# A change to a kernel

A Trainium2 kernel in raw Bass. Each change is traced through the code before it is run; then its result is given, and at the end why.

## The inputs

The reference program's inputs, by name, type and shape:

~~~text
L0_attn_hidden_states: float32 [8, 256, 128]
L0_attn_Wq: float32 [256, 128]
L0_attn_Wk: float32 [256, 128]
L0_attn_Wv: float32 [1024, 128]
L0_attn_Wo: float32 [128, 1024]
L0_ffn_mix_kernel: float32 [3, 128]
L0_ffn_W1: float32 [9, 128, 32]
L0_ffn_b1: float32 [9, 32]
L0_ffn_W2: float32 [9, 32, 128]
L0_ffn_b2: float32 [9, 128]
L0_ffn_Wo1: float32 [128, 32]
L0_ffn_bo1: float32 [32]
L0_ffn_Wo2: float32 [32, 9]
L0_ffn_bo2: float32 [9]
L0_ffn_gamma: float32 [128]
L0_ffn_beta: float32 [128]
~~~

## The kernel

This version passes the check below. Parts that the changes do not touch are left out, as marked.

~~~python
from contextlib import ExitStack
import concourse.bass as bass
from concourse import mybir
F32 = mybir.dt.float32
BF16 = mybir.dt.bfloat16
ALU = mybir.AluOpType
ACT = mybir.ActivationFunctionType
AX = mybir.AxisListType
P = 128
NSEQ, L, D = 8, 256, 128
NT = L // P
HEADS, FEAT, HD = 16, 16, 64
GROUP = 4
NG = HEADS // GROUP
HALF = HD // 2
PATHS, DM = 9, 32
HID = PATHS * DM
SLAB = 4
KCH = (PATHS + HID) // 3
QSLOT = (0, 0, 0, 1, 1, 2)
KSLOT = (0, 1, 2, 0, 1, 0)
NSLOT = len(QSLOT)
STACK_COUNT = 16 * 2 * NSLOT
EPS_LN = 1e-5
EPS_DEN = 1e-12
LAST = NSEQ + 2
FULL = ["fxt", "v1", "th", "v3", "sc", "h0", "h1", "h2", "h3", "ht0", "ht1", "ht2", "ht3", "b0", "b1",
        "w2", "o", "axt", "ot", "q", "k", "v0", "v2"]
ENDING = ["fxt", "th", "sc", "b0", "b1", "h1", "o", "h0", "ot", "ht1", "ht0", "w2"]
FIRST = ["fxt", "th", "sc", "bias", "h0", "h1", "ht0", "ht1", "w2", "wq", "wk", "wv0", "wv1",
         "axt", "q", "k", "v0", "v2", "wo0", "wo1"]
BANK = {"fxt": 0, "v1": 1, "th": 2, "v3": 0, "sc": 1, "h0": 2, "h1": 0, "h2": 1, "h3": 2,
        "ht0": 0, "ht1": 1, "ht2": 2, "ht3": 0, "b0": 1, "b1": 2, "w2": 0, "o": 1, "axt": 2, "ot": 0,
        "q": 1, "k": 2, "v0": 0, "v2": 1,
        "wq": 1, "wk": 2, "wv0": 0, "wv1": 1, "bias": 0, "wo0": 2, "wo1": 0}
NBANK = 3
FIRST_LOOP = 2
def ends(t):
    return not isinstance(t, int) or 2 <= t < LAST
def attends(t):
    return not isinstance(t, int) or 1 <= t <= NSEQ
def prepares(t):
    return not isinstance(t, int) or t < NSEQ
def tiles(t):
    if not isinstance(t, int) or FIRST_LOOP <= t < NSEQ:
        return slice(0, SLAB)
    return slice(NT, SLAB) if t in (NSEQ, LAST) else slice(0, NT)
def scaled_on_vector(t):
    return isinstance(t, int) and (t == 0 or t >= LAST)
def tile_range(t):
    return range(tiles(t).start, tiles(t).stop)
def order(t):
    if isinstance(t, int) and t == 0:
        return FIRST
    if isinstance(t, int) and t == NSEQ + 1:
        return ENDING
    dropped = [f"{h}{j}" for h in ("h", "ht") for j in range(SLAB) if j not in tile_range(t)]
    if not ends(t):
        dropped += ["b0", "b1", "o", "ot"]
    if not attends(t):
        dropped += ["v1", "v3"]
    if not prepares(t):
        dropped += ["axt", "q", "k", "v0", "v2"]
    return [n for n in FULL if n not in dropped]
def on_bank(names, b):
    return sum(BANK[n] == b for n in names)
def fills_before_step(b, t):
    n = 0
    for u in range(FIRST_LOOP if not isinstance(t, int) else t):
        n += on_bank(order(u), b)
    return n if isinstance(t, int) else (t - FIRST_LOOP) * on_bank(FULL, b) + n
def fills_before(name, t):
    b = BANK[name]
    return b, fills_before_step(b, t) + on_bank(order(t)[:order(t).index(name)], b)
def fills_through_last_out(t):
    b = BANK["ot"]
    return b, fills_before_step(b, t) - (0 if isinstance(t, int) and t > NSEQ else 1)
def macaron(nc, x_d, wq_d, wk_d, wv_d, wo_d, mix_d, w1_d, b1_d, w2_d, b2_d, wo1_d, bo1_d, wo2_d, bo2_d,
            gamma_d, beta_d, out_d):
    with ExitStack() as ctx:
        def sb(name, shape, dt=F32):
            return ctx.enter_context(nc.sbuf_tensor(name, shape, dt))
        def ps(name, shape):
            return ctx.enter_context(nc.psum_tensor(name, shape, F32))
        def sem(name):
            return ctx.enter_context(nc.semaphore(name))
# ... lines 87 to 93 left out
        eps = sb("eps", [P, 1])
        descending = sb("descending", [P, SLAB, PATHS])
        wq_in = sb("wq_in", [P, NT, D])
        wk_in = sb("wk_in", [P, NT, D])
# ... lines 98 to 119 left out
        X = sb("X", [P, SLAB, D])
# ... lines 121 to 151 left out
        V = sb("V", [P, NT, HEADS * HD])
        A = [sb(f"A{i}", [P, 4, GROUP, P]) for i in range(2)]
        num = sb("num", [P, NG, 2, L])
# ... lines 155 to 161 left out
        S = ps("S", [P, 3, 512])
        N = ps("N", [P, 512])
        Dn = ps("Dn", [P, 512])
        G = [ps(f"G{i}", [P, 512]) for i in range(NBANK)]
        filled = [sem(f"bank{i}_filled") for i in range(NBANK)]
        emptied = [sem(f"bank{i}_emptied") for i in range(NBANK)]
        mix_loaded = sem("mix_loaded")
        ffn_loaded = sem("ffn_loaded")
# ... lines 170 to 175 left out
        ident_ready = sem("ident_ready")
        zeros_ready = sem("zeros_ready")
        const_ready = sem("const_ready")
        diag_weights_ready = sem("diag_weights_ready")
# ... lines 180 to 207 left out
        av_done = sem("av_done")
        num_ready = sem("num_ready")
# ... lines 210 to 217 left out
        def await_bank(pe, name, t=0):
            b, n = fills_before(name, t)
            if not (isinstance(n, int) and n == 0):
                pe.wait_ge(emptied[b], n)
            return G[b], filled[b]
        def await_filled(eng, name, t=0):
            b, n = fills_before(name, t)
            eng.wait_ge(filled[b], n + 1)
            return G[b], emptied[b]
        def wait_apart(eng, *waits):
            values = [v if isinstance(v, int) else eng.to_reg(v) for _, v in waits]
            eng.wait_ge(x_loaded, 16)
            for (signal, _), v in zip(waits, values):
                eng.wait_ge(signal, v)
        def by_feature(bank):
            return bank[:, 0:HEADS * FEAT].rearrange("p (c r f) -> p c f r", c=2, r=8)
        class Chain:
            def __init__(self, eng, sem, base=0):
                self.eng, self.sem, self.base, self.n = eng, sem, base, 0
            def mark(self, ins):
                ins.then_inc(self.sem, 1)
                self.n += 1
            def wait(self):
                self.eng.wait_ge(self.sem, self.base + self.n)
            def then(self, ins):
                self.mark(ins)
                self.wait()
        block = ctx.enter_context(nc.Block())
        @block.sync
        def _(sp):
            def load_x(t):
                sp.dma_start(X[:, 0:NT, :], x_d[t].rearrange("(n p) d -> p n d", p=P)).then_inc(x_loaded, 16)
# ... lines 250 to 270 left out
            for e in range(2):
                sp.dma_start(wo_in[:, e, :, :].rearrange("p g (j f) -> p (g j) f", f=HALF), wo_heads[e])\
                  .then_inc(wo_loaded, 16)
            def load_next_x(t, seq):
                wait_apart(sp, (xn_ready, t + 1), (xb_ready, t + 1))
                load_x(seq)
            def store_out(t):
                wait_apart(sp, (x_new_ready, 2 * t + 2))
                sp.dma_start(out_d[t - 3].rearrange("(n p) d -> p n d", p=P),
                             x_new[:, NT:SLAB, :]).then_inc(stored, 16)
            def restack(t):
                if not (isinstance(t, int) and t == 0):
                    wait_apart(sp, (s_filled[0], 4 * t), (s_filled[1], 4 * t))
                for part in range(3):
                    for i, (stack, slots) in enumerate(((qs, QSLOT), (ks, KSLOT))):
                        sp.wait_ge(part_ready[part], 2 * t + i + 1)
                        for j in range(NSLOT):
                            if slots[j] == part:
                                sp.dma_start(stack[FEAT * j:FEAT * (j + 1), :].rearrange("f (r x) -> f r x", r=8),
                                             parts[:, i, part, :]).then_inc(stack_loaded, 16)
# ... lines 291 to 308 left out
                             x_new[:, NT * half:NT * (half + 1), :]).then_inc(stored, 16)
            sp.wait_ge(stored, 16 * NSEQ)
            sp.wait_ge(stack_loaded, STACK_COUNT * NSEQ)
        @block.gpsimd
        def _(pool):
            link = Chain(pool, pool_step)
            def select(v, compare, fill, base, pattern, channel, signal=None):
                link.wait()
                ins = pool.affine_select(out=v, in_=v, compare_op=compare, fill=fill, base=base,
                                         pattern=pattern, channel_multiplier=channel)
                if signal is None:
                    link.mark(ins)
                else:
                    ins.then_inc(signal, 1)
            pool.memset(minus_half[:, :], -0.5)
            pool.memset(minus_one[:, :], -1.0)
            link.mark(pool.memset(ident[:, :], 0.0))
            select(ident[:, :], ALU.not_equal, 1.0, 0, [[-1, P]], 1, ident_ready)
            def inverse_std(moments_t, rstd_t, ready, signal, t, j):
                wait_apart(pool, (ready, t + 1))
                link.then(pool.tensor_scalar(rstd_t[:, j], moments_t[:, j, 1], EPS_LN, 1.0, ALU.add, ALU.mult))
                pool.tensor_tensor(rstd_t[:, j], rstd_t[:, j], minus_half[:, j], ALU.pow).then_inc(signal, 1)
            def input_scaling(t):
                j = tiles(t)
                if scaled_on_vector(t):
                    inverse_std(moments, rstd, in_moments, in_rstd, t, j)
                    return
                wait_apart(pool, (in_moments, t + 1))
                link.then(pool.tensor_scalar(rstd[:, j], moments[:, j, 1], EPS_LN, 1.0, ALU.add, ALU.mult))
                link.then(pool.tensor_tensor(rstd[:, j], rstd[:, j], minus_half[:, j], ALU.pow))
                link.then(pool.tensor_tensor(shift[:, j], rstd[:, j], moments[:, j, 0], ALU.mult))
                pool.tensor_tensor(shift[:, j], shift[:, j], minus_one[:, j], ALU.mult).then_inc(in_rstd, 1)
            def constants():
                pool.memset(eps[:, :], 2 * EPS_DEN)
                pool.memset(xT[:, :, 0:1], 0.0)
                pool.memset(xT[:, :, L + 1:L + 2], 0.0)
                for p in range(PATHS):
                    pool.memset(descending[:, :, p:p + 1], float(PATHS - p))
                pool.memset(X[:, NT:SLAB, :], 0.0).then_inc(zeros_ready, 1)
                link.mark(pool.memset(wo2_diag[:, :, :], 1.0))
                select(wo2_diag[:, :, :], ALU.is_ge, 0.0, 0, [[-DM, SLAB], [0, PATHS]], 1)
                select(wo2_diag[:, :, :], ALU.is_ge, 0.0, DM - 1, [[DM, SLAB], [0, PATHS]], -1)
                link.mark(pool.memset(b1_diag[:, :, :], 1.0))
                select(b1_diag[:, :, :], ALU.is_ge, 0.0, 0, [[3 * DM, 3], [-DM, PATHS]], 1)
                select(b1_diag[:, :, :], ALU.is_ge, 0.0, DM - 1, [[-3 * DM, 3], [DM, PATHS]], -1)
                link.wait()
                pool.wait_ge(gate_loaded, 16 * 3)
                pool.tensor_tensor(wo2_diag[:, :, :], wo2_diag[:, :, :],
                                   wo2_rows[:, :].unsqueeze(1).to_broadcast([P, SLAB, PATHS]), ALU.mult)
                pool.wait_ge(bias_loaded, 16 * 3)
                pool.tensor_tensor(b1_diag[:, :, :], b1_diag[:, :, :],
                                   b1_rows[:, :].unsqueeze(2).to_broadcast([3 * DM, 3, PATHS]), ALU.mult)\
                    .then_inc(diag_weights_ready, 1)
                pool.wait_ge(scale_loaded, 16 * 2)
                pool.tensor_scalar(gamma_half[:, :], gamma[:, :], 0.5, 1.0, ALU.mult, ALU.mult)
                pool.tensor_scalar(beta_half[:, :], beta[:, :], 0.5, 1.0, ALU.mult, ALU.mult)\
                    .then_inc(halves_ready, 1)
            def attention_constants():
                link.mark(pool.memset(causal[:, :], 1.0))
                select(causal[:, :], ALU.is_ge, 0.0, 0, [[1, P]], -1)
                link.mark(pool.memset(head_row[:, :, :], 0.0))
                link.wait()
                for g in range(NG):
                    v = head_row[:, g, :].rearrange("p (a b) -> p a b", b=NG)[:, :, g:g + 1]
                    link.mark(pool.memset(v, 1.0))
                link.then(pool.memset(minus_after[:, :], -1.0))
                for j in range(GROUP):
                    for c in range(2):
                        rows = slice(HALF * j, HALF * j + NG * (c + 1))
                        link.then(pool.memset(minus_after[rows, c:c + 1], 0.0))
                v = pick_row[:, :, :].rearrange("p g (j f) -> p g j f", f=HALF)
                link.mark(pool.memset(v, 0.0))
                for c in range(3):
                    select(v, ALU.not_equal, 1.0, -NG * c, [[-1, NG], [-HALF, GROUP], [0, HALF]], 1,
                           const_ready if c == 2 else None)
            def residual(t):
                j = tiles(t)
                if isinstance(t, int) and t == 0:
                    pool.wait_ge(halves_ready, 1)
                else:
                    pool.wait_ge(x_new_ready, 2 * t)
                pool.wait_ge(xn_ready, t + 1)
                pool.tensor_tensor(xb[:, j, :], X[:, j, :],
                                   beta_half[:, :].unsqueeze(1).to_broadcast([P, j.stop - j.start, D]),
                                   ALU.add).then_inc(xb_ready, 1)
            def off_diagonal(t, g):
                n = (t - 1) * NG + g + 2
                wait_apart(pool, (squared[0], n), (squared[1], n))
                a = A[g % 2][:, 2, :, :]
                pool.tensor_scalar(a, a, 1.0, 1.0, ALU.add, ALU.mult).then_inc(off_ready, 1)
            def sum_keys(t, g):
                n = (t - 1) * NG + g + 1
                pool.wait_ge(off_ready, n)
                pool.wait_ge(diag_ready, n)
                a = A[g % 2]
                pool.tensor_tensor(a[:, 3, :, :], a[:, 2, :, :], a[:, 0, :, :], ALU.add).then_inc(sum_ready, 1)
            def keep_residuals(t):
                if ends(t):
                    if not (isinstance(t, int) and t == 2):
                        b, n = fills_through_last_out(t)
                        wait_apart(pool, (emptied[b], n))
                    link.then(pool.tensor_scalar(x_res[:, :, :], x_kept[:, :, :], 1.0, 1.0, ALU.mult, ALU.mult))
                    pool.sem_inc(x_res_ready, 1)
                if attends(t):
                    wait_apart(pool, (x_new_ready, 2 * t - 1))
                    pool.tensor_scalar(x_kept[:, :, :], x_new[:, 0:NT, :], 1.0, 1.0, ALU.mult, ALU.mult)\
                        .then_inc(kept_ready, 1)
            def cut_inverse(seq):
                wait_apart(pool, (rden_ready, seq + 1))
                for i, (src, dst) in enumerate(((rden, rden_rest), (rden_rest, rden_parts))):
                    if i > 0:
                        wait_apart(pool, (link.sem, link.base + link.n))
                    link.then(pool.tensor_scalar(rden_high[:, i, :], src[:, :], minus_after[:, i:i + 1], 1.0,
                                                 ALU.mult, ALU.mult))
                    ins = pool.tensor_tensor(dst[:, :], src[:, :], rden_high[:, i, :], ALU.add)
                    if i == 0:
                        link.mark(ins)
                    else:
                        ins.then_inc(rden_parts_ready, 1)
            def second_parts(t):
                for i in range(2):
                    b, n = fills_before("qk"[i], t)
                    waits = [(emptied[b], n + 1)]
                    if not (isinstance(t, int) and t == 0):
                        waits.append((stack_loaded, STACK_COUNT * t))
                    wait_apart(pool, *waits)
                    pool.tensor_scalar(parts[:, i, 1, :], rest[:, i, :], 1.0, 1.0, ALU.mult, ALU.mult)\
                        .then_inc(part_ready[1], 1)
            def step(t):
                residual(t)
                keep_residuals(t)
                if ends(t):
                    cut_inverse(t - 2)
                z_job = lambda: inverse_std(z_moments, z_rstd, z_moments_ready, z_rstd_ready, t, tiles(t))
                in_job = lambda: input_scaling(t + 1)
                if isinstance(t, int) and t > NSEQ:
                    if t < LAST:
                        in_job()
                    z_job()
                    return
                if attends(t):
                    off_diagonal(t, 0)
                    sum_keys(t, 0)
                z_job()
                if attends(t):
                    off_diagonal(t, 1)
                    sum_keys(t, 1)
                if prepares(t):
                    inverse_std(a_moments, a_rstd, a_moments_ready, a_rstd_ready, t, slice(0, NT))
                if attends(t):
                    off_diagonal(t, 2)
                    sum_keys(t, 2)
                in_job()
                if attends(t):
                    off_diagonal(t, 3)
                if prepares(t):
                    second_parts(t)
                if attends(t):
                    sum_keys(t, 3)
            input_scaling(0)
            constants()
            step(0)
            attention_constants()
            step(1)
            first = link.n
            with pool.Fori(FIRST_LOOP, NSEQ) as t:
                link.base, link.n = (t - FIRST_LOOP) * POOL_STEPS + first, 0
                step(t)
                assert link.n == POOL_STEPS
            link.base, link.n = first + POOL_STEPS * (NSEQ - FIRST_LOOP), 0
            for t in range(NSEQ, LAST + 1):
                step(t)
        @block.scalar
        def _(act):
            copy = lambda out, src: act.activation(out, src, ACT.Copy)
            def take_weights(*names):
                for name in names:
                    g_, done = await_filled(act, name)
                    src = g_[:, :]
                    if name in ("wq", "wk"):
                        dst, src = {"wq": wqT, "wk": wkT}[name][:, :, :, :], by_feature(g_)
                    elif name in ("wv0", "wv1"):
                        i = int(name[2])
                        dst = wvT[:, 512 * i:512 * i + 512]
                    else:
                        i = int(name[2])
                        dst, src = woT[:, 4 * i:4 * i + 4, :], src.rearrange("p (a b) -> p a b", b=P)
                    copy(dst, src).then_inc(done, 1)
            for signal in (squared[0], squared[1], num_ready, den_ready):
                act.sem_inc(signal, 1)
            def norm_in(t):
                act.wait_ge(in_rstd, t + 1)
                for j in tile_range(t):
                    ins = act.activation(xn[:, j, :], X[:, j, :], ACT.Identity, bias=shift[:, j:j + 1],
                                         scale=rstd[:, j:j + 1])
                ins.then_inc(xn_ready, 1)
            def transposed_slab(t):
                g_, done = await_filled(act, "fxt", t)
                if not (isinstance(t, int) and t == 0):
                    act.wait_ge(xm_ready, t)
                else:
                    act.wait_ge(zeros_ready, 1)
                s = slice(tiles(t).start // NT, tiles(t).stop // NT)
                copy(xT[:, s, 1:L + 1], g_[:, :].rearrange("p (s t) -> p s t", s=NT)[:, s, :]).then_inc(done, 1)
            def tanh(t):
                g_, done = await_filled(act, "th", t)
                if isinstance(t, int) and t == 0:
                    act.wait_ge(gate_loaded, 16 * 3)
                rows = slice(DM * tiles(t).start, DM * tiles(t).stop)
                act.activation(th[rows, :], g_[rows, 0:P], ACT.Tanh, bias=bo1[rows, 0:1]).then_inc(done, 1)
            def hidden_transposed(t, j):
                g_, done = await_filled(act, f"ht{j}", t)
                copy(hT[0:KCH, j, :], g_[0:KCH, 0:3 * P]).then_inc(done, 1)
            def square(t, g):
                n = (t - 1) * NG + g
                a = A[g % 2]
                for p, (dst, src) in enumerate(((a[:, 0, :, :], S[:, 0, :].rearrange("p (h q) -> p h q", h=GROUP)),
                                                (a[:, 1:3, :, :].rearrange("p b h q -> p h b q"),
                                                 S[:, 1:3, :].rearrange("p s (h b q) -> p (s h) b q", h=2, b=2)))):
                    act.wait_ge(s_filled[p], n + 1)
                    if p == 0 and not (isinstance(n, int) and n < 2):
                        act.wait_ge(av_done, n - 1)
                    act.activation(dst, src, ACT.Square, bias=1.0, scale=0.25).then_inc(squared[p], 1)
            def take_num(seq, g):
                act.wait_ge(av_done, seq * NG + g + 1)
                copy(num[:, g, :, :], N[:, :].rearrange("p (e q) -> p e q", e=2)).then_inc(num_ready, 1)
            def take_den(seq):
                act.wait_ge(av_done, (seq + 1) * NG)
                act.activation(den[:, :], Dn[:, 0:L], ACT.Identity, bias=eps[:, 0:1]).then_inc(den_ready, 1)
            def take_out(t):
                g_, done = await_filled(act, "o", t)
                copy(oT[:, :], g_[:, 0:L]).then_inc(done, 1)
            def first_parts(t):
                for i, name in enumerate("qk"):
                    g_, _ = await_filled(act, name, t)
                    if not (isinstance(t, int) and t == 0):
                        act.wait_ge(stack_loaded, STACK_COUNT * t)
                    copy(parts[:, i, 0, :], g_[:, :]).then_inc(part_ready[0], 1)
            def take_value(t, i):
                g_, done = await_filled(act, f"v{i}", t)
                copy(V[:, i // 2, 512 * (i % 2):512 * (i % 2) + 512], g_[:, :]).then_inc(done, 1)
            def step(t):
                first = isinstance(t, int) and t == 0
                transposed_slab(t)
                if ends(t):
                    take_den(t - 2)
                if attends(t):
                    take_value(t, 1)
                tanh(t)
                if ends(t):
                    take_num(t - 2, 3)
                if isinstance(t, int) and t == NSEQ + 1:
                    take_out(t)
                    hidden_transposed(t, 1)
                    hidden_transposed(t, 0)
                    return
                if attends(t):
                    take_value(t, 3)
                for j in tile_range(t):
                    hidden_transposed(t, j)
                if first:
                    take_weights("wq", "wk", "wv0", "wv1")
                if attends(t):
                    square(t, 0)
                    square(t, 1)
                    take_num(t - 1, 0)
                    square(t, 2)
                if ends(t):
                    take_out(t)
                if attends(t):
                    take_num(t - 1, 1)
                if prepares(t):
                    g_, done = await_filled(act, "axt", t)
                    copy(xaT[:, :], g_[:, 0:L]).then_inc(done, 1)
                if attends(t):
                    square(t, 3)
                if prepares(t):
                    first_parts(t)
                if not scaled_on_vector(t + 1):
                    norm_in(t + 1)
                if prepares(t):
                    take_value(t, 0)
                if attends(t):
                    take_num(t - 1, 2)
                if prepares(t):
                    take_value(t, 2)
                if first:
                    take_weights("wo0", "wo1")
            step(0)
            step(1)
            with act.Fori(FIRST_LOOP, NSEQ) as t:
                step(t)
            for t in range(NSEQ, LAST + 1):
                step(t)
        @block.vector
        def _(dve):
            link = Chain(dve, dve_step)
            def statistics(src, st, mo, tiles, signal):
                for i in tiles:
                    ins = dve.bn_stats(st[:, i, :], src[:, i, :])
                link.mark(ins)
                wait_apart(dve, (link.sem, link.base + link.n))
                for i in tiles:
                    ins = dve.bn_aggr(mo[:, i, :], st[:, i, :])
                ins.then_inc(signal, 1)
            def normalise(dst, src, mo, rs, tiles):
                for i in tiles:
                    ins = dve.tensor_scalar(dst[:, i, :], src[:, i, :], mo[:, i, 0:1], rs[:, i:i + 1],
                                            ALU.subtract, ALU.mult)
                return ins
            def norm_in_statistics(t):
                if not (isinstance(t, int) and t > NSEQ):
                    dve.wait_ge(x_loaded, 16 * t + 16)
                if not isinstance(t, int) or t > FIRST_LOOP:
                    b, n = fills_before("ot", t - 1)
                    dve.wait_ge(emptied[b], n + 1)
                elif t == FIRST_LOOP:
                    dve.wait_ge(zeros_ready, 1)
                statistics(X, stats, moments, tile_range(t), in_moments)
            def norm_in(t):
                dve.wait_ge(in_rstd, t + 1)
                normalise(xn, X, moments, rstd, tile_range(t)).then_inc(xn_ready, 1)
            def mix_tokens(t):
                b, n = fills_before("fxt", t)
                dve.wait_ge(emptied[b], n + 1)
                if isinstance(t, int) and t == 0:
                    dve.wait_ge(mix_loaded, 16)
                s = slice(tiles(t).start // NT, tiles(t).stop // NT)
                link.then(dve.tensor_scalar(xm[:, s, :], xT[:, s, 0:L], mix[:, 0:1], None, ALU.mult))
                link.then(dve.scalar_tensor_tensor(xm[:, s, :], xT[:, s, 1:L + 1], mix[:, 1:2], xm[:, s, :],
                                                   ALU.mult, ALU.add))
                dve.scalar_tensor_tensor(xm[:, s, :], xT[:, s, 2:L + 2], mix[:, 2:3], xm[:, s, :],
                                         ALU.mult, ALU.add).then_inc(xm_ready, 1)
            def choose_path(t):
                g_, done = await_filled(dve, "sc", t)
                j = tiles(t)
                n = j.stop - j.start
                if isinstance(t, int) and t == 0:
                    dve.wait_ge(gate_loaded, 16 * 3)
                dve.tensor_tensor(score[:, j, :], g_[:, 0:n * PATHS].rearrange("p (a b) -> p a b", b=PATHS),
                                  bo2[:, j, :], ALU.add).then_inc(done, 1)
                dve.wait_ge(done, fills_before("sc", t)[1] + 1)
                link.then(dve.tensor_reduce(best[:, j], score[:, j, :], AX.X, ALU.max))
                wide = best[:, j].unsqueeze(2).to_broadcast([P, n, PATHS])
                link.then(dve.tensor_tensor(hit[:, j, :], score[:, j, :], wide, ALU.is_ge))
                link.then(dve.tensor_tensor(hit[:, j, :], hit[:, j, :], descending[:, j, :], ALU.mult))
                link.then(dve.tensor_reduce(best[:, j], hit[:, j, :], AX.X, ALU.max))
                link.then(dve.tensor_tensor(hm[:, j, 0:PATHS], hit[:, j, :], wide, ALU.is_equal))
            def bias_rows():
                g_, done = await_filled(dve, "bias")
                dve.tensor_tensor(w2[0:PATHS, 0, :], g_[0:PATHS, 0:D], b2[:, :], ALU.add).then_inc(done, 1)
            def mask_hidden(t, j):
                g_, done = await_filled(dve, f"h{j}", t)
                dve.tensor_tensor(hm[:, j, PATHS:].rearrange("p (a b) -> p a b", b=DM),
                                  g_[:, 0:HID].rearrange("p (a b) -> p a b", b=DM),
                                  hm[:, j, 0:PATHS].unsqueeze(2).to_broadcast([P, PATHS, DM]),
                                  ALU.mult).then_inc(done, 1)
            def add_paths(t):
                g_, done = await_filled(dve, "w2", t)
                j = tiles(t)
                dve.tensor_tensor(z[:, j, :], g_[:, :].rearrange("p (a b) -> p a b", b=D)[:, j, :], xn[:, j, :],
                                  ALU.add).then_inc(done, 1)
                dve.wait_ge(done, fills_before("w2", t)[1] + 1)
                statistics(z, z_stats, z_moments, tile_range(t), z_moments_ready)
            def centre_out(t):
                if isinstance(t, int) and t == 0:
                    dve.wait_ge(halves_ready, 1)
                dve.wait_ge(z_moments_ready, t + 1)
                for j in tile_range(t):
                    ins = dve.scalar_tensor_tensor(zn[:, j, :], z[:, j, :], z_moments[:, j, 0:1], gamma_half[:, :],
                                                   ALU.subtract, ALU.mult)
                link.mark(ins)
            def scale_out(t, half):
                if NT * half not in tile_range(t):
                    dve.wait_ge(x_new_ready, 2 * t + half)
                    dve.sem_inc(x_new_ready, 1)
# ... lines 685 to 689 left out
                if j.start == tiles(t).start:
                    dve.wait_ge(xb_ready, t + 1)
                if half == 0 and not (isinstance(t, int) and t == 0):
                    dve.wait_ge(kept_ready, min(t, NSEQ) if isinstance(t, int) else t)
                if half == 1 and isinstance(t, int) and t >= NSEQ:
# ... lines 695 to 699 left out
            def norm_seq_statistics(t):
                dve.wait_ge(x_new_ready, 2 * t + 1)
                statistics(x_new, a_stats, a_moments, range(NT), a_moments_ready)
            def norm_seq(t):
                dve.wait_ge(a_rstd_ready, t + 1)
                normalise(xa, x_new, a_moments, a_rstd, range(NT)).then_inc(xa_ready, 1)
            def split_rest(t):
                for i, name in enumerate("qk"):
                    g_, done = await_filled(dve, name, t)
                    dve.wait_ge(part_ready[0], 2 * t + i + 1)
                    dve.tensor_tensor(rest[:, i, :], g_[:, :], parts[:, i, 0, :], ALU.subtract)\
                        .then_inc(done, 1)
            def third_parts(t):
                for i in range(2):
                    dve.wait_ge(part_ready[1], 2 * t + i + 1)
                    dve.tensor_tensor(parts[:, i, 2, :], rest[:, i, :], parts[:, i, 1, :], ALU.subtract)\
                        .then_inc(part_ready[2], 1)
            def mask_diagonal(t, g):
                n = (t - 1) * NG + g + 2
                if isinstance(n, int) and n == 2:
                    dve.wait_ge(const_ready, 1)
                dve.wait_ge(squared[0], n)
                dve.wait_ge(squared[1], n)
                a = A[g % 2][:, 0:2, :, :].rearrange("p b h q -> p (b h) q")
                dve.scalar_tensor_tensor(a, a, 1.0, causal[:, :].unsqueeze(1).to_broadcast([P, 2 * GROUP, P]),
                                         ALU.add, ALU.mult).then_inc(diag_ready, 1)
            def invert_den(seq):
                dve.wait_ge(den_ready, seq + 2)
                dve.reciprocal(rden[:, :], den[:, :]).then_inc(rden_ready, 1)
            def divide(t, i):
                g_, done = await_filled(dve, f"b{i}", t)
                dve.wait_ge(num_ready, (t - 2) * NG + 2 * i + 3)
                wide = g_[:, :].rearrange("p (g q) -> p g q", g=2).unsqueeze(2).to_broadcast([P, 2, 2, L])
                dve.tensor_tensor(yT[:, 2 * i:2 * i + 2, :, :], num[:, 2 * i:2 * i + 2, :, :], wide,
                                  ALU.mult).then_inc(done, 1)
            def add_attention(t):
                g_, done = await_filled(dve, "ot", t)
                dve.wait_ge(x_res_ready, t - 1)
                dve.wait_ge(xb_ready, t + 1)
                j = slice(0, NT) if isinstance(t, int) and t == NSEQ else slice(NT, SLAB)
                dve.tensor_tensor(X[:, j, :], g_[:, 0:L].rearrange("p (a b) -> p a b", b=D),
                                  x_res[:, :, :], ALU.add).then_inc(done, 1)
            def step(t):
                if not (isinstance(t, int) and t == LAST):
                    mix_tokens(t)
                if isinstance(t, int) and t == NSEQ + 1:
                    ending_step(t)
                    return
                if ends(t):
                    invert_den(t - 2)
                choose_path(t)
                if isinstance(t, int) and t == 0:
                    bias_rows()
                for j in tile_range(t):
                    mask_hidden(t, j)
                if ends(t):
                    divide(t, 0)
                if attends(t):
                    mask_diagonal(t, 0)
                if ends(t):
                    divide(t, 1)
                add_paths(t)
                centre_out(t)
                if attends(t):
                    mask_diagonal(t, 1)
                scale_out(t, 0)
                if prepares(t):
                    norm_seq_statistics(t)
                scale_out(t, 1)
                if prepares(t):
                    norm_seq(t)
                if attends(t):
                    mask_diagonal(t, 2)
                if ends(t):
                    add_attention(t)
                if not (isinstance(t, int) and t == LAST):
                    norm_in_statistics(t + 1)
                if prepares(t):
                    split_rest(t)
                if attends(t):
                    mask_diagonal(t, 3)
                if prepares(t):
                    third_parts(t)
            def ending_step(t):
                invert_den(t - 2)
                choose_path(t)
                divide(t, 0)
                divide(t, 1)
                mask_hidden(t, 1)
                mask_hidden(t, 0)
                add_attention(t)
                norm_in_statistics(t + 1)
                norm_in(t + 1)
                add_paths(t)
                centre_out(t)
                mix_tokens(t + 1)
                scale_out(t, 0)
                scale_out(t, 1)
            norm_in_statistics(0)
            norm_in(0)
            step(0)
            step(1)
            first = link.n
            with dve.Fori(FIRST_LOOP, NSEQ) as t:
                link.base, link.n = (t - FIRST_LOOP) * DVE_STEPS + first, 0
                step(t)
                assert link.n == DVE_STEPS, link.n
            link.base, link.n = first + DVE_STEPS * (NSEQ - FIRST_LOOP), 0
            for t in range(NSEQ, LAST + 1):
                step(t)
        @block.tensor
        def _(pe):
            pe.wait_ge(ident_ready, 1)
            def transpose_weights(*names):
                for name in names:
                    i = 4 * int(name[2]) if len(name) == 3 else 0
                    if name[1] == "o":
                        pe.wait_ge(wo_loaded, 16 * 2)
                        sources = [wo_in[:, c % 2, c // 2, :] for c in range(i, i + 4)]
                    else:
                        pe.wait_ge(qkv_loaded, 16 * 3)
                        sources = {"wq": [wq_in[:, c, :] for c in range(2)],
                                   "wk": [wk_in[:, c, :] for c in range(2)],
                                   "wv": [wv_in[:, c, :] for c in range(i, i + 4)]}[name[0:2]]
                    g_, done = await_bank(pe, name)
                    for c, src in enumerate(sources):
                        mm = pe.transpose(g_[:, P * c:P * (c + 1)], src, ident[:, :])
                    mm.then_inc(done, 1)
            def path_biases():
                pe.wait_ge(diag_weights_ready, 1)
                pe.wait_ge(bias_loaded, 16 * 3)
                g_, done = await_bank(pe, "bias")
                for c in range(3):
                    mm = pe.matmul(g_[0:PATHS, 0:D], b1_diag[:, c, :], w2_paths[:, c, :], start=(c == 0),
                                   stop=(c == 2))
                mm.then_inc(done, 1)
            def transpose_slab(t):
                pe.wait_ge(xn_ready, t + 1)
                g_, done = await_bank(pe, "fxt", t)
                for j in tile_range(t):
                    mm = pe.transpose(g_[:, P * j:P * (j + 1)], xn[:, j, :], ident[:, :])
                mm.then_inc(done, 1)
            xm_tiles = xm[:, :, :].rearrange("p s t -> p (s t)")
            def gate_hidden(t):
                if isinstance(t, int) and t == 0:
                    pe.wait_ge(ffn_loaded, 16 * 2)
                pe.wait_ge(xm_ready, t + 1)
                g_, done = await_bank(pe, "th", t)
                for j in tile_range(t):
                    mm = pe.matmul(g_[DM * j:DM * (j + 1), 0:P], wo1[:, :], xm_tiles[:, P * j:P * (j + 1)],
                                   start=True, stop=True, skip_group_check=True)
                mm.then_inc(done, 1)
            def gate_scores(t):
                b, n = fills_before("th", t)
                pe.wait_ge(emptied[b], n + 1)
                if isinstance(t, int) and t == 0:
                    pe.wait_ge(diag_weights_ready, 1)
                g_, done = await_bank(pe, "sc", t)
                j = tiles(t)
                rows = slice(DM * j.start, DM * j.stop)
                pe.matmul(g_[:, 0:PATHS * (j.stop - j.start)], th[rows, :],
                          wo2_diag[rows, j, :].rearrange("p j a -> p (j a)"), start=True, stop=True)\
                    .then_inc(done, 1)
            def path_hidden(t, j):
                g_, done = await_bank(pe, f"h{j}", t)
                pe.matmul(g_[:, 0:HID], xm_tiles[:, P * j:P * (j + 1)], w1[:, :, :].rearrange("p a b -> p (a b)"),
                          start=True, stop=True).then_inc(done, 1)
            def transpose_hidden(t, j):
                b, n = fills_before(f"h{j}", t)
                pe.wait_ge(emptied[b], n + 1)
                g_, done = await_bank(pe, f"ht{j}", t)
                for c in range(3):
                    mm = pe.transpose(g_[0:KCH, P * c:P * (c + 1)], hm[:, j, KCH * c:KCH * (c + 1)], ident[:, :])
                mm.then_inc(done, 1)
            def path_out(t):
                if isinstance(t, int) and t == 0:
                    b, n = fills_before("bias", 0)
                    pe.wait_ge(emptied[b], n + 1)
                    pe.wait_ge(w2_loaded, 16 * 2)
                g_, done = await_bank(pe, "w2", t)
                for j in tile_range(t):
                    b, n = fills_before(f"ht{j}", t)
                    pe.wait_ge(emptied[b], n + 1)
                    for c in range(3):
                        mm = pe.matmul(g_[:, D * j:D * (j + 1)], hT[0:KCH, j, P * c:P * (c + 1)], w2[0:KCH, c, :],
                                       start=(c == 0), stop=(c == 2))
                mm.then_inc(done, 1)
            def scores(t, g):
# ... lines 888 to 901 left out
                mm.then_inc(s_filled[1], 1)
            def values(seq, g):
                n = seq * NG + g
                if isinstance(n, int) and n == 0:
                    pe.wait_ge(const_ready, 1)
# ... lines 907 to 909 left out
                if g == 0:
                    pe.wait_ge(den_ready, seq + 1)
                    for name in ("v0", "v2"):
                        b = BANK[name]
                        pe.wait_ge(emptied[b], fills_before_step(b, seq + 1))
                a = A[g % 2]
                for e in range(2):
# ... lines 917 to 928 left out
            def spread_den(t, i):
                pe.wait_ge(rden_parts_ready, t - 1)
                g_, done = await_bank(pe, f"b{i}", t)
                for k in range(2):
                    mm = pe.matmul(g_[:, L * k:L * (k + 1)], pick_row[:, 2 * i + k, :], rden_parts[:, :], start=True,
                                   stop=True)
                mm.then_inc(done, 1)
            def project_out(t):
                g_, done = await_bank(pe, "o", t)
                for c in range(2 * NG):
                    if c % NG == 0:
                        b, n = fills_before(f"b{c // NG}", t)
                        pe.wait_ge(emptied[b], n + 1)
                    mm = pe.matmul(g_[:, 0:L], woT[:, c, :], yT[:, c // 2, c % 2, :], start=(c == 0),
                                   stop=(c == 2 * NG - 1))
                mm.then_inc(done, 1)
            def transpose_out(t):
                b, n = fills_before("o", t)
                pe.wait_ge(emptied[b], n + 1)
                g_, done = await_bank(pe, "ot", t)
                for i in range(NT):
                    mm = pe.transpose(g_[:, P * i:P * (i + 1)], oT[:, P * i:P * (i + 1)], ident[:, :])
                mm.then_inc(done, 1)
            def transpose_seq(t):
                pe.wait_ge(xa_ready, t + 1)
                g_, done = await_bank(pe, "axt", t)
                for i in range(NT):
                    mm = pe.transpose(g_[:, P * i:P * (i + 1)], xa[:, i, :], ident[:, :])
                mm.then_inc(done, 1)
            def project_qk(t):
                b, n = fills_before("axt", t)
                pe.wait_ge(emptied[b], n + 1)
                for name, w in (("q", wqT), ("k", wkT)):
                    g_, done = await_bank(pe, name, t)
                    for c in range(2):
                        mm = pe.matmul(g_[:, L * c:L * (c + 1)], w[:, c, :, :].rearrange("p f r -> p (f r)"),
                                       xaT[:, :], start=True, stop=True)
                    mm.then_inc(done, 1)
            def project_v(t, i):
                g_, done = await_bank(pe, f"v{i}", t)
                pe.matmul(g_[:, :], xaT[:, P * (i // 2):P * (i // 2 + 1)],
                          wvT[:, 512 * (i % 2):512 * (i % 2) + 512], start=True, stop=True).then_inc(done, 1)
            def step(t):
                first = isinstance(t, int) and t == 0
                transpose_slab(t)
                if ends(t):
                    values(t - 2, 3)
                if attends(t):
                    project_v(t, 1)
                gate_hidden(t)
                if attends(t):
                    project_v(t, 3)
                gate_scores(t)
                if isinstance(t, int) and t == NSEQ + 1:
                    ending_step(t)
                    return
                if first:
                    path_biases()
                for j in tile_range(t):
                    if attends(t) and j == tiles(t).stop - (1 if tiles(t).stop - tiles(t).start > NT else 2):
                        scores(t, 0)
                    path_hidden(t, j)
                for j in tile_range(t):
                    transpose_hidden(t, j)
                if ends(t):
                    spread_den(t, 0)
                    spread_den(t, 1)
                path_out(t)
                if first:
                    transpose_weights("wq", "wk", "wv0", "wv1")
                if attends(t):
                    scores(t, 1)
                    values(t - 1, 0)
                    scores(t, 2)
                if ends(t):
                    project_out(t)
                if attends(t):
                    values(t - 1, 1)
                if prepares(t):
                    transpose_seq(t)
                if ends(t):
                    transpose_out(t)
                if attends(t):
                    scores(t, 3)
                if prepares(t):
                    project_qk(t)
                if attends(t):
                    values(t - 1, 2)
                if prepares(t):
                    project_v(t, 0)
                    project_v(t, 2)
                if first:
                    transpose_weights("wo0", "wo1")
            def ending_step(t):
                spread_den(t, 0)
                spread_den(t, 1)
                path_hidden(t, 1)
                project_out(t)
                path_hidden(t, 0)
                transpose_out(t)
                transpose_hidden(t, 1)
                transpose_hidden(t, 0)
                path_out(t)
            step(0)
            step(1)
            with pe.Fori(FIRST_LOOP, NSEQ) as t:
                step(t)
            for t in range(NSEQ, LAST + 1):
                step(t)
DVE_STEPS = 11
POOL_STEPS = 9
_INS = ["L0_attn_hidden_states", "L0_attn_Wq", "L0_attn_Wk", "L0_attn_Wv", "L0_attn_Wo", "L0_ffn_mix_kernel",
        "L0_ffn_W1", "L0_ffn_b1", "L0_ffn_W2", "L0_ffn_b2", "L0_ffn_Wo1", "L0_ffn_bo1", "L0_ffn_Wo2",
        "L0_ffn_bo2", "L0_ffn_gamma", "L0_ffn_beta"]
def kernel(**inputs):
    import numpy as _np
    import concourse.bacc as _bacc
    from concourse import mybir as _mybir
    from concourse.bass_utils import run_bass_kernel_spmd as _run
    nc = _bacc.Bacc("TRN2", target_bir_lowering=False, num_devices=1)
    arrays, args = {}, []
    for name in _INS:
        a = _np.ascontiguousarray(inputs[name])
        arrays[f"in_{name}_dram"] = a
        args.append(nc.dram_tensor(f"in_{name}_dram", a.shape, _mybir.dt.from_np(a.dtype), kind="ExternalInput").ap())
    args.append(nc.dram_tensor("out_0_dram", (NSEQ, L, D), _mybir.dt.float32, kind="ExternalOutput").ap())
    macaron(nc, *args)
    r = _run(nc, [arrays], core_ids=[0])
    return r.results[0]["out_0_dram"]
~~~

## The check

Each version is built for the chip and then run in the instruction-level simulator with its race detector on. The run must end, and the outputs must be finite and agree with the reference within bounds. A version can fail by a data race, a semaphore race, a deadlock, NaN or inf, wrong values, a read of memory that it has not written, or a refusal by the build. The simulator fills memory that was never written with NaN and refuses most reads of bytes that still belong to an earlier tile.

## Change 1, to the kernel above

~~~diff
--- before.py
+++ after.py
@@ -564,12 +564,12 @@
                     return
                 if attends(t):
                     take_value(t, 3)
+                    square(t, 0)
                 for j in tile_range(t):
                     hidden_transposed(t, j)
                 if first:
                     take_weights("wq", "wk", "wv0", "wv1")
                 if attends(t):
-                    square(t, 0)
                     square(t, 1)
                     take_num(t - 1, 0)
                     square(t, 2)
@@ -752,11 +752,10 @@
                     bias_rows()
                 for j in tile_range(t):
                     mask_hidden(t, j)
+                if attends(t):
+                    mask_diagonal(t, 0)
                 if ends(t):
                     divide(t, 0)
-                if attends(t):
-                    mask_diagonal(t, 0)
-                if ends(t):
                     divide(t, 1)
                 add_paths(t)
                 centre_out(t)
~~~

### Trace

1. Hunk 1 (ACT `step`): `square(t, 0)` moves from after the `hidden_transposed` loop to just after `take_value(t, 3)`. It touches PSUM `S`, `A[0]`, `s_filled`, `squared` and `av_done`. Hunk 2 (DVE `step`): `mask_diagonal(t, 0)` moves ahead of `divide(t, 0)`, leaving the two divides adjacent. It touches `A[0]`, `squared`, `diag_ready`, `num`, `yT`, and banks 1 and 2 (`b0`, `b1`). No shape, operand or semaphore count changes, and `mask_diagonal` and `divide` do not use `link`, so `DVE_STEPS` still fits.

2. Does hunk 1 close a wait cycle? `square(t, 0)` needs `s_filled[p]` at n + 1, which `scores(t, 0)` raises. For a middle step (t = 4, tiles 0..3) PE issues `scores(t, 0)` at j = 3, after `path_hidden` 0, 1 and 2. Those need bank 2 emptied of `th` (ACT `tanh`, earlier), bank 0 emptied of `v3` (`take_value(t, 3)`, directly before the moved call) and bank 1 emptied of `sc` (DVE `choose_path`). None waits for `hidden_transposed`. At t = 1 the scores come at j = 0, and at t = 8 at j = 2, the first tile of its range. The waits inside `scores` are left out; the printed ones form no cycle.

3. May the earlier square overwrite an `A[0]` still being read? `act.wait_ge(av_done, n - 1)` with n = (t-1)*4: at t = 4, n = 12, so 11 is required, which is `values(2, 2)`, the previous user of `A[0]`. That was issued in step 3, before this point. The guard moves with the call.

4. Can DVE stick at the moved mask? It waits `squared[0]` and `squared[1]` at (t-1)*4 + 2, met by `square(t, 0)` given the initial `sem_inc`. `h3` comes after `scores(t, 0)` on PE and needs only `mask_hidden(t, 0)`, which DVE has already passed. The mask does not depend on `b0` or a divide. No cycle here.

5. What did the old place of the mask order? `divide(t, 0)` reads `num[:, 0:2]`. ACT's `take_num(t - 1, 0)` writes `num[:, 0]` after `act.wait_ge(av_done, seq * NG + g + 1)`, that is after `values(t-1, 0)`. The product uses the `A[0]` made by `square(t, 0)`, the mask and `sum_keys(t, 0)`, the last printed as `pool.wait_ge(diag_ready, n)`. Formerly the increment of `diag_ready` for n came from an instruction behind `divide(t, 0)` on the VectorE queue, which the Trainium skill's PSUM page calls strict FIFO. So the chain divide 0, mask 0, sum keys, values 0, take num 0 protected the read.

6. In the new order `diag_ready` rises before `divide(t, 0)` is issued. Does anything else hold `take_num(t - 1, 0)`? Take t = 2: the divide waits `num_ready` ≥ 3, a lower bound only, then reads sequence 0's groups 0 and 1. `take_num(1, 0)` waits `av_done` ≥ 5.
   - ACT in front: `square(2, 1)` waits `s_filled` and `av_done` ≥ 4, neither tied to the divide.
   - PE in front of `values(1, 0)`: `spread_den` 0 takes bank 1 after `ht1`, `spread_den` 1 takes bank 2 after `ht2`, and `path_out` takes bank 0 after `ht3`; ACT empties all three. The first PE wait on the divide's increment is in `project_out`, `fills_before(f"b{c // NG}", t)`, which comes after `values(t - 1, 0)`.
   - Printed waits in `values` at g == 0: `den_ready`, and `emptied` for fills before step t; neither reaches this step's `b0`. Lines 907-909 and 917-928 are left out.
   - Pool: `off_diagonal` and `sum_keys(t, 0)` precede `z_job`, and `keep_residuals` and `cut_inverse` wait on earlier results.

   So the read of `num[:, 0]` by DVE and its overwrite by ACT are unordered, for t = 2 through 8.

7. Are later groups exposed too? `take_num(t-1, 1)` follows `values(t-1, 1)`, issued after `project_out`, which waits for both divides. Group 1 is therefore covered, and groups 2 and 3 come later still. Only group 0 loses its order.

8. Weighing: the deadlock suspicions close on the printed waits. The lost write-after-read order on `num[:, 0]` is there on every trip with both `ends` and `attends`. Values may well survive by timing, since `path_out`, `scores(t, 1)` and the product lie between, but the race detector should report it first, at t = 2. The remaining doubt is a wait hidden in the omitted part of `values`.

Verdict before the run: it fails with a data race (chance of passing: 7 in 100).

### Result

The version failed with a data race.

~~~text
RaceCondition: Single-core race (core 0)
WRITE(num) without proper synchronization with prior op READ(num) which is DVE instruction #99, but this WRITE is only synchronized with DVE instructions through #98.
Prior Instruction I-1202 : DVE TensorTensor wait:S[num_ready]>=R[DVE_tmp_1199] out=[dt.float32@yT_set:[[2048, 128], [1, 1024]]] in=[dt.float32@num_set:[[2048, 128], [1, 1024]], dt.float32@G1_set:[[512, 128], [256, 2], [0, 2], [1, 256]]] op=AluOpType.mult  update:S[bank1_emptied]++1
Current Instruction I-819 : ACT Activation wait:S[av_done]>=R[Activation_tmp_788] out=[dt.float32@num_set:[[2048, 128], [1, 512]]] in=[dt.float32@N_set:[[512, 128], [1, 512]], 0, 1, 0] func=ActivationFunctionType.Copy  update:S[num_ready]++1
~~~

## Trying a fix

Step 6 found this fault. I-1202 (DVE #99, source G1) is `divide(t, 0)` reading `num`; I-819 is the ACT copy of `take_num(t - 1, 0)`, ordered only through #98. ACT must await that divide's `bank1_emptied` increment; both moved calls can stay.

~~~diff
--- before.py
+++ after.py
@@ -572,4 +572,7 @@
                 if attends(t):
                     square(t, 1)
+                    if ends(t):
+                        b, n = fills_before("b0", t)
+                        act.wait_ge(emptied[b], n + 1)
                     take_num(t - 1, 0)
                     square(t, 2)
~~~

The count `fills_before("b0", t)` + 1 includes the increment of `divide(t, 0)`, so the copy follows the read. The divide needs `b0`, earlier `num` groups and the mask, all fed by work that ACT issues before this wait, so no cycle appears. The next bank 1 fill, `o`, already waits for the same count, so no semaphore race is expected. Left-out lines and one more register-valued wait in the ACT loop are the remaining risks. Chance of passing: 88 in 100.

The patched version passed the check.

The run confirms that the added wait ends the reported race without a deadlock; the patched version was not run on a chip. It cures the fault and keeps both moved calls. Against the failed version some overlap is given up: the ACT copy, and `square(t, 2)` queued behind it, now wait for `divide(t, 0)`, as they did before the change through the chain of step 5. The same wait on PE before `values(t - 1, 0)` is another place, which no run tested.

## Why change 1 failed

The deciding rule, from code and message: a write by one engine over bytes that another engine may still be reading needs an ordering signal. The Trainium skill's overview says that engines run in parallel and meet only through semaphores, and calls unsynchronised access a real hazard. Before the change the `diag_ready` chain of step 5 was that signal. On a chip group 0 could be lost when the divide is late; not run.

The trace in hindsight. The verdict before the run was right, and for the right cause. Step 6 decided it, on the chain set out in step 5. The line that step 6 quotes as the first PE wait on the divide's increment is not the first: `await_bank(pe, "o", t)`, at the top of `project_out`, already waits for it, because `o` refills bank 1 after `b0`. Both waits come after `values(t - 1, 0)`, so the argument stands.

Recounted: `num_ready` ≥ 3 and `av_done` ≥ 5 at t = 2; `av_done` ≥ 11 at t = 4; seven exposed trips, t = 2 through 8.

Step 6 also rested on left-out lines of `scores`, since `scores(t, 1)` precedes `values(t - 1, 0)`, but named only those of `values`. The result settles that no left-out wait there orders the divide before the write. The message prints register waits, so its waits alone do not confirm the forecast trip t = 2. The patched version passed with the one missing wait added on ACT.

To carry over. When an instruction moves ahead of another on one queue, check whether its semaphore increment was also what told other engines that the overtaken instruction had finished reading a buffer they later overwrite.
